# Re-timing of the setup phase's key bursts: the feature/value plan, the first batch's mask and label work, the score-bias load and the row sums

A Trainium2 kernel in Tile, reviewed for correctness before it was run.

## The reference

~~~python
import numpy as np
import jax
import jax.numpy as jnp
def _softmax(x, axis=-1):
    return jax.nn.softmax(x, axis=axis)
def _gelu(x):
    return jax.nn.gelu(x, approximate=True)
def _silu(x):
    return jax.nn.silu(x)
def _sigmoid(x):
    return jax.nn.sigmoid(x)
def _layernorm(x, axis=-1, eps=1e-05):
    m = jnp.mean(x, axis=axis, keepdims=True)
    v = jnp.var(x, axis=axis, keepdims=True)
    return (x - m) / jnp.sqrt(v + eps)
def _scatter_add(tgt, idx, src, axis=0):
    return tgt.at[idx].add(src)
def _segment_sum(src, seg, n):
    return jax.ops.segment_sum(src, seg, n)
kernel_name = 'mk_cond_seq_d1_seqx_r2_a43de0'
def setup_inputs(seed: int=0):
    np.random.seed(seed)
    _w = jnp.asarray
    def _rec_inputs():
        import jax
        import jax.numpy as jnp
        _rk = jax.random.key(seed)
        x = 1.648e-05 + 1 * jax.random.normal(jax.random.fold_in(_rk, 1), (16, 512, 512), jnp.float32)
        _lenS = 512 - jax.random.randint(jax.random.fold_in(_rk, 7), (16,), 0, max(1, 512 // 4) + 1, jnp.int32)
        _lenS2 = 512 - jax.random.randint(jax.random.fold_in(_rk, 8), (16,), 0, max(1, 512 // 4) + 1, jnp.int32)
        cond_1024 = 0.00191187 + 0.999416 * jax.random.normal(jax.random.fold_in(_rk, 11), (16, 512), jnp.float32)
        _validS = jnp.arange(512)[None, :] < _lenS[:, None]
        _validS2 = jnp.arange(512)[None, :] < _lenS2[:, None]
        _causal = jnp.tril(jnp.ones((512, 512), dtype=bool))
        mask_BxSxSx11_ik0 = jnp.where(jnp.ones((16, 512, 512, 11), dtype=bool), 0, 1).astype(jnp.int32)
        return (x, cond_1024, mask_BxSxSx11_ik0)
    x, cond_1024, mask_BxSxSx11_ik0 = _rec_inputs()
    def _L0_cond_setup():
        import jax, jax.numpy as jnp
        import numpy as np
        NONGT = 20
        H = 16
        NEG = -9000000000000000.0
        def _gat_attention(self_feat, cond_adj, label_bias, Wq, bq, Wk, bk, Wout, bout):
            B, N, F = self_feat.shape
            ng = min(NONGT, N)
            dh = F // H
            kv = self_feat[:, :ng]
            qh = (self_feat @ Wq.T + bq).reshape(B, N, H, dh)
            kh = (kv @ Wk.T + bk).reshape(B, ng, H, dh)
            aff = jnp.einsum('bnhd,bmhd->bnhm', qh, kh) * (1.0 / np.sqrt(dh))
            mask = cond_adj[:, :, None, :] > 0
            aff = jnp.where(mask, aff, NEG) + label_bias[:, :, None, :]
            w = jax.nn.softmax(aff, axis=-1)
            out_t = jnp.einsum('bnhm,bmf->bnhf', w, kv)
            out = jnp.einsum('bnhf,hgf->bnhg', out_t, Wout) + bout.reshape(H, F // H)
            return out.reshape(B, N, F)
        def _forward(v, q, adj, W_self, b_self, w_bias, b_bias, Wq, bq, Wk, bk, Wout, bout):
            adj_f = adj.astype(jnp.float32)
            exp_v = v
            row_zero = exp_v.sum(-1) == 0
            q_exp = jnp.where(row_zero[..., None], 0.0, q[:, None, :])
            vcq = jnp.concatenate([exp_v, q_exp], axis=-1)
            self_feat = vcq @ W_self.T + b_self
            output = self_feat
            for d in range(2):
                A = adj_f if d == 0 else jnp.swapaxes(adj_f, 1, 2)
                A = A[:, :, :NONGT, :]
                cond = A.sum(-1)
                vb = A @ w_bias + b_bias
                output = output + _gat_attention(self_feat, cond, vb, Wq[d], bq[d], Wk[d], bk[d], Wout[d], bout[d])
            rel = jax.nn.relu(output)
            return exp_v + rel
        key = jax.random.key(seed)
        ks = jax.random.split(key, 8)
        B, N, L, F, Q = (128, 36, 11, 512, 512)
        IN = F + Q
        s = 0.02
        return {'v': jax.random.normal(ks[0], (B, N, F), jnp.float32), 'q': jax.random.normal(ks[1], (B, Q), jnp.float32), 'adj': jax.random.randint(ks[2], (B, N, N, L), 0, 2, jnp.int32), 'W_self': jax.random.normal(ks[3], (F, IN), jnp.float32) * s, 'b_self': jnp.zeros((F,), jnp.float32), 'w_bias': jax.random.normal(ks[4], (L,), jnp.float32) * s, 'b_bias': jnp.zeros((), jnp.float32), 'Wq': jax.random.normal(ks[5], (2, F, F), jnp.float32) * s, 'bq': jnp.zeros((2, F), jnp.float32), 'Wk': jax.random.normal(ks[6], (2, F, F), jnp.float32) * s, 'bk': jnp.zeros((2, F), jnp.float32), 'Wout': jax.random.normal(ks[7], (2, H, F // H, F), jnp.float32) * s, 'bout': jnp.zeros((2, F), jnp.float32)}
    _L0_cond_all = _L0_cond_setup()
    _L0_cond_in = {k: v for k, v in _L0_cond_all.items() if k in ('W_self', 'b_self', 'w_bias', 'b_bias', 'Wq', 'bq', 'Wk', 'bk', 'Wout', 'bout')}
    del _L0_cond_all
    return {'x': x, 'cond_1024': cond_1024, 'mask_BxSxSx11_ik0': mask_BxSxSx11_ik0, 'L0_cond_W_self': _L0_cond_in['W_self'], 'L0_cond_b_self': _L0_cond_in['b_self'], 'L0_cond_w_bias': _L0_cond_in['w_bias'], 'L0_cond_b_bias': _L0_cond_in['b_bias'], 'L0_cond_Wq': _L0_cond_in['Wq'], 'L0_cond_bq': _L0_cond_in['bq'], 'L0_cond_Wk': _L0_cond_in['Wk'], 'L0_cond_bk': _L0_cond_in['bk'], 'L0_cond_Wout': _L0_cond_in['Wout'], 'L0_cond_bout': _L0_cond_in['bout']}
def reference(x, cond_1024, mask_BxSxSx11_ik0, L0_cond_W_self, L0_cond_b_self, L0_cond_w_bias, L0_cond_b_bias, L0_cond_Wq, L0_cond_bq, L0_cond_Wk, L0_cond_bk, L0_cond_Wout, L0_cond_bout):
    import jax
    import jax.numpy as jnp
    def _L0_cond_ref(v, q, adj, W_self, b_self, w_bias, b_bias, Wq, bq, Wk, bk, Wout, bout):
        import jax, jax.numpy as jnp
        import numpy as np
        NONGT = 20
        H = 16
        NEG = -9000000000000000.0
        def _gat_attention(self_feat, cond_adj, label_bias, Wq, bq, Wk, bk, Wout, bout):
            B, N, F = self_feat.shape
            ng = min(NONGT, N)
            dh = F // H
            kv = self_feat[:, :ng]
            qh = (self_feat @ Wq.T + bq).reshape(B, N, H, dh)
            kh = (kv @ Wk.T + bk).reshape(B, ng, H, dh)
            aff = jnp.einsum('bnhd,bmhd->bnhm', qh, kh) * (1.0 / np.sqrt(dh))
            mask = cond_adj[:, :, None, :] > 0
            aff = jnp.where(mask, aff, NEG) + label_bias[:, :, None, :]
            w = jax.nn.softmax(aff, axis=-1)
            out_t = jnp.einsum('bnhm,bmf->bnhf', w, kv)
            out = jnp.einsum('bnhf,hgf->bnhg', out_t, Wout) + bout.reshape(H, F // H)
            return out.reshape(B, N, F)
        def _forward(v, q, adj, W_self, b_self, w_bias, b_bias, Wq, bq, Wk, bk, Wout, bout):
            adj_f = adj.astype(jnp.float32)
            exp_v = v
            row_zero = exp_v.sum(-1) == 0
            q_exp = jnp.where(row_zero[..., None], 0.0, q[:, None, :])
            vcq = jnp.concatenate([exp_v, q_exp], axis=-1)
            self_feat = vcq @ W_self.T + b_self
            output = self_feat
            for d in range(2):
                A = adj_f if d == 0 else jnp.swapaxes(adj_f, 1, 2)
                A = A[:, :, :NONGT, :]
                cond = A.sum(-1)
                vb = A @ w_bias + b_bias
                output = output + _gat_attention(self_feat, cond, vb, Wq[d], bq[d], Wk[d], bk[d], Wout[d], bout[d])
            rel = jax.nn.relu(output)
            return exp_v + rel
        return _forward(v, q, adj, W_self, b_self, w_bias, b_bias, Wq, bq, Wk, bk, Wout, bout)
    x = _L0_cond_ref(x, cond_1024, mask_BxSxSx11_ik0, L0_cond_W_self, L0_cond_b_self, L0_cond_w_bias, L0_cond_b_bias, L0_cond_Wq, L0_cond_bq, L0_cond_Wk, L0_cond_bk, L0_cond_Wout, L0_cond_bout)
    return x
_drawn_inputs = setup_inputs
def setup_inputs(seed=0):
    import zlib
    import numpy as np
    out = dict(_drawn_inputs(seed))
    spreads = {'L0_cond_b_self': (0.0, 0.1),
     'L0_cond_bq': (0.0, 0.1),
     'L0_cond_bk': (0.0, 0.1),
     'L0_cond_bout': (0.0, 0.1)}
    factors = {}
    for name, (base, spread) in spreads.items():
        noise = np.random.default_rng([zlib.crc32(name.encode()), seed]).standard_normal(out[name].shape)
        drawn = base * np.exp(spread * noise) if base else spread * noise
        out[name] = jnp.asarray(drawn.astype(out[name].dtype))
    for name, factor in factors.items():
        out[name] = (out[name] * factor).astype(out[name].dtype)
    return out
~~~

## The kernel before

This version passed the check below.

Parts that the change does not touch are left out, as marked.

~~~python
from contextlib import ExitStack
import concourse.bass as bass
import concourse.tile as tile
from concourse import mybir
from concourse._compat import with_exitstack
F32 = mybir.dt.float32
I32 = mybir.dt.int32
BF16 = mybir.dt.bfloat16
AF = mybir.ActivationFunctionType
ALU = mybir.AluOpType
AX = mybir.AxisListType
P = 128
NEG = -9000000000000000.0
@with_exitstack
def gat_kernel(
    ctx: ExitStack,
    tc: tile.TileContext,
    xT,
    xn,
    xkvT,
    qT,
    adj,
# ... lines 23 to 34 left out
):
    nc = tc.nc
    B, F, N = xT.shape
    NG, L = adj.shape[4], adj.shape[5]
    H, DH = 16, 32
    C = F // P
    HL = P // DH
    NT = N // P
    BM = B * NG
    S = 2 * NG
    W = H * S
    ND = NG - 1
    WD = H * 2 * ND
    R = P // HL
    ORDERED = [(2 * j + k, 2 * a + l) for j, l in ((0, 0), (1, 0), (1, 1), (0, 1)) for k in range(2) for a in range(2)]
    HA = 2
    RA = P // HA
    HH = H // HA
    UW = WD // C
    FW = W // C
    NH = N // 2
    NE = NG // 2
    HN = NH - NE
    HF = F // 2
    MW = 16
    RW = NG - MW
    SCALE = float(1.0 / DH**0.5)
    PSUM = bass.MemoryType.PSUM
    DRAM = bass.MemoryType.DRAM
    const = ctx.enter_context(tc.tile_pool(name="const", bufs=1))
    dram = ctx.enter_context(tc.tile_pool(name="dram", bufs=1, space=DRAM))
    load = ctx.enter_context(tc.tile_pool(name="load", bufs=2))
    sfp = ctx.enter_context(tc.tile_pool(name="sfp", bufs=3))
    msk = ctx.enter_context(tc.tile_pool(name="msk", bufs=2))
    acc = {}
    own = ctx.enter_context(tc.tile_pool(name="ps_own", bufs=1, space=PSUM))
    ps_v, ps_u = (own.tile([P, 512], F32, name=f"ps_{n}") for n in "vu")
    def bank(name, at=0):
        if at % C > 1:
            return (ps_u, ps_v)[at % C - 2]
        return acc["pool"].tile([P, 512], F32, tag="acc", name=name)
    ctx.enter_context(tc.manual_schedule())
    ws_v = const.tile([P, C, F], F32, name="ws_v")
    ws_s = const.tile([P, 4, 2, F // 2], F32, name="ws_s")
    qw = const.tile([P, C, 32], F32, name="qw")
    bo = const.tile([P, C], F32, name="bo")
    wb_sb = const.tile([P, L], F32, name="wb_sb")
    bb_sb = const.tile([P, 1], F32, name="bb_sb")
    kvn = const.tile([P, C, BM], F32, name="kvn")
    qd = const.tile([P, 2, 32], F32, name="qd")
    g01 = const.tile([P, 2, C * C, UW], F32, name="g01")
    zero = const.tile([P, P], F32, name="zero")
    cq_d = dram.tile([B, H, 2, NG], F32, name="cq_d")
    vw_d = dram.tile([2, C, BM, P], F32, name="vw_d")
    bd_d = dram.tile([C, B, 32, 2, P], F32, name="bd_d")
    g_d = dram.tile([C * C, P, B - 2, WD // C], F32, name="g_d")
    nz_d = dram.tile([B, N], F32, name="nz_d")
# ... lines 92 to 95 left out
    def load_x(b, ks):
        if b not in xs:
            own = {"tag": "x", "bufs": 3} if b % C < C - 1 else {"tag": "x3", "bufs": 1}
            xs[b] = (load if b % C < C - 1 else xsum).tile([P, C, N], F32, name=f"x{b}", **own)
        at = slice(ks[0], ks[-1] + 1)
        nc.sync.dma_start(xs[b][:, at], xT[b].rearrange("(c p) n -> p c n", p=P)[:, at])
    def load_xn(b, h):
        t = xns[b, h] = load.tile([P, 2, F], F32, tag="xn", name=f"xn{b}_{h}")
        nc.sync.dma_start(t, xn[b].rearrange("(p j) f -> p j f", j=4)[:, 2 * h : 2 * h + 2])
    def load_adj(b, h):
        if b not in adjs:
            adjs[b] = load.tile([P, C, S * L], I32, tag="adj", name=f"adj{b}", bufs=1)
        at = bass.ts(h, 2)
        nc.sync.dma_start(adjs[b][:, at], adj[b, :, at].rearrange("p t d m l -> p t (d m l)"))
    def load_cq(b):
        cqs[b] = load.tile([P, HA, FW], F32, tag="cq", name=f"cq{b}", bufs=1)
# ... lines 112 to 119 left out
    def load_values(b):
        vds[b] = work.tile([P, HA, 2, P], F32, tag="vd", name=f"vd{b}")
# ... lines 122 to 133 left out
    def blocks(_):
        bb, vv = value_blocks()
        for d in range(2):
            nc.sync.dma_start(bb[:, bass.ts(d, MW), 0], vv[d, :, :MW])
    def shared_blocks(_):
        bb, vv = value_blocks()
        for e in range(HL):
            for d in range(2):
                at, w = e * 2 * RW + d * RW, bass.ts(e, DH)
                nc.sync.dma_start(bb[:, at : at + RW, 1, w], vv[d, :, MW:, w])
    def row_sum(b, j):
        if b not in rss:
            rss[b] = msk.tile([P, 4], F32, tag="rs", name=f"rs{b}")
        t = xns[b, j // 2]
        nc.scalar.activation(t[:, j % 2], t[:, j % 2], AF.Identity, accum_out=rss[b][:, j : j + 1])
    def row_flag(b):
        t = held[0] = msk.tile([P, 4], F32, tag="nz4", name=f"nz4_{b}")
# ... lines 151 to 153 left out
    def load_nz(b):
        nzs[b] = load.tile([P, N], F32, tag="nz", name=f"nz{b}")
        nc.sync.dma_start(nzs[b], nz_d[b : b + 1].partition_broadcast(P))
    def row_sums(b):
        held_sums[b] = load.tile([P, 2, F], F32, tag="xn", name=f"rx{b}")
# ... lines 159 to 182 left out
    def new_self(b):
        sfs[b] = sfp.tile([P, C, N], F32, tag="sf", name=f"sf{b}")
# ... lines 185 to 199 left out
    def place(b, kind, n):
        if b:
            return xsum.tile([P, 2, HN], F32, tag=f"{kind}{n}", name=f"{kind}{b}_{n}")
        if kind not in early:
            early[kind] = sfp.tile([P, C, N], F32, tag="sf", name=f"early_{kind}")
# ... lines 205 to 237 left out
    def feature_copy(b, n):
        t = us[b, n] = xsum.tile([P, 2, HN], F32, tag=f"f{n}", name=f"f{b}_{n}")
        nc.scalar.copy(t, side(ps_u))
    def feature_second(b):
        t = us[b, 2] = xsum.tile([P, 2, HN], F32, tag="f2", name=f"f{b}_2")
# ... lines 243 to 259 left out
    def label_sums(b):
        if b not in prods:
            prods[b] = msk.tile([P, C * S, L + 1], F32, tag="prod", name=f"prod{b}", bufs=1)
        return prods[b]
    def labels(b, rows=slice(0, C * S)):
        return adjs[b].rearrange("p t (m l) -> p (t m) l", l=L)[:, rows]
    def first_mask_mul(h):
        rows = bass.ts(h, 2 * S)
        p = label_sums(0)[:, rows, :L]
        nc.scalar.copy(p, labels(0, rows))
        nc.gpsimd.tensor_mul(p, p, wb_sb.unsqueeze(1).to_broadcast([P, 2 * S, L]))
    def first_mask_count(h):
        rows = bass.ts(h, 2 * S)
        mask_count(0, rows)
# ... lines 274 to 279 left out
    def mask_count(b, rows=slice(0, C * S)):
        if b not in conds:
            conds[b] = msk.tile([P, C * S], F32, tag="cond", name=f"cond{b}", bufs=1)
# ... lines 283 to 285 left out
    def mask_sum(b, rows=slice(0, C * S)):
        if rows.start == 0:
            sums[b, "mask"] = msk.tile([P, C * S], F32, tag="add", name=f"add{b}", bufs=1)
        nc.vector.tensor_reduce(sums[b, "mask"][:, rows], prods[b][:, rows], AX.X, ALU.add)
    def mask_spread(b, units=(0, 1), halves=range(HA)):
        at = slice(units[0], units[-1] + 1)
        if b not in both:
            both[b] = msk.tile([P, 2, C, S], F32, tag="both", name=f"both{b}")
# ... lines 294 to 310 left out
    def key_sum(b, n):
        t = sums[b, "t", n] = xsum.tile([P, 2, HA, UW], F32, tag=f"k{n}", name=f"k{b}_{n}")
# ... lines 313 to 318 left out
    def self_sum(b, n):
        t = sums[b, "s", n] = xsum.tile([P, 2, NH], F32, tag=f"s{n}", name=f"s{b}_{n}")
# ... lines 321 to 352 left out
    def bias_difference(b):
        t = diffs[b] = load.tile([P, FW], F32, tag="cqd", name=f"cqd{b}", bufs=1)
        nc.gpsimd.tensor_sub(t, cqs[b][:, 1], cqs[b][:, 0])
    def score_part(b, n):
        return xsum.tile([P, C, FW], F32, tag=f"u{n}", name=f"u{b}_{n}")
# ... lines 358 to 363 left out
    def unit(b, i, l):
        t = soft_w[b, i, l] = soft.tile([P, C, FW], F32, tag=f"s{i}{l}", name=f"s{b}_{i}{l}", bufs=1)
# ... lines 366 to 383 left out
    def unit_sum(b, i, l):
        sm = us[b, "sum", i, l] = soft.tile([P, 32], F32, tag=f"sm{i}{l}", name=f"sm{b}_{i}{l}", bufs=1)
# ... lines 386 to 390 left out
    def unit_turn(b, i, l):
        if b not in wts:
            wts[b] = work.tile([P, 2, HA, W], F32, tag="wt", name=f"wt{b}", bufs=2)
# ... lines 394 to 424 left out
    def relu(b, a):
        outs[b, a] = work.tile([P, HA, N], F32, tag=f"o{a}", name=f"o{b}_{a}")
# ... lines 427 to 433 left out
    with tc.tile_pool(name="setup", bufs=1) as sp, tc.tile_pool(
        name="ps_acc", bufs=2, space=PSUM
    ) as acc["pool"], tc.tile_pool(name="ps_s", bufs=2, space=PSUM) as ps_s:
        wo_sb = sp.tile([P, 2, C, F], F32, name="wo_sb")
        kvT = sp.tile([P, C, BM], F32, name="kvT")
        wq_sb = sp.tile([P, 2, C, F], F32, name="wq_sb")
        khD = sp.tile([P, 2 * C, B * ND], F32, name="khD")
        q_sb = sp.tile([P, C, B], F32, name="q_sb")
        bs_sb = sp.tile([P, C], F32, name="bs_sb")
        bk_sb = sp.tile([P, 2, C], F32, name="bk_sb")
        bq_sb = sp.tile([P, 2, C], F32, name="bq_sb")
        bo_sb = sp.tile([P, 2, C], F32, name="bo_sb")
        bqw = sp.tile([P, 2, C], F32, name="bqw")
        bqbd = sp.tile([P, 2, C, DH], F32, name="bqbd")
        ones = sp.tile([P, P], F32, name="ones")
        br_sb = load.tile([P, N], F32, tag="nz", name="br_sb")
        ws_q = load.tile([P, C, F], F32, tag="x", name="ws_q", bufs=3)
        wk_sb = [sfp.tile([P, C, F], F32, tag="sf", name=f"wk{d}") for d in range(2)]
        with tc.tile_pool(name="setup_k", bufs=1) as sk:
            xkv = sk.tile([P, C, BM], F32, name="xkv")
            nzk = sk.tile([P, BM], F32, name="nzk")
            rsk = sk.tile([P, BM], F32, name="rsk")
            nc.vector.memset(ones, 1.0)
            ps_q = ps_s.tile([P, 2, 512], F32, tag="s", name="ps_q4")
# ... lines 458 to 460 left out
            mean = sk.tile([P, HL, P], BF16, name="mean")
# ... lines 462 to 519 left out
            ps = ps_s.tile([P, 2, 512], F32, tag="s", name="ps_q")
            BQ = BM // HL
# ... lines 522 to 525 left out
            flags = sk.tile([P, BQ], BF16, name="flags")
# ... lines 527 to 531 left out
                        ws_q[:, k].rearrange("p (c a x) -> p a c x", a=HL, x=DH)[:, a],
                        start=(k == 0), stop=(k == C - 1),
                    )
            nc.vector.transpose(qw.rearrange("p c x -> p (c x)"), ps_q[:, 0, :P])
            for q in range(HL):
                nc.tensor.matmul(ps[:, 1, bass.ts(q, BQ)], mean[:, q], flags, start=True, stop=True)
            nc.scalar.copy(nzk, ps[:, 1, :BM])
            for fc in range(C):
                kv_terms(fc, 3)
            qps = []
            for fc in range(C):
                qp = sk.tile([P, B, NG], F32, tag="qp", name=f"qp{fc}", bufs=4)
                engine = nc.gpsimd if fc else nc.vector
                engine.tensor_mul(
                    qp, nzk.rearrange("p (b m) -> p b m", m=NG),
                    qw[:, fc, :B].unsqueeze(2).to_broadcast([P, B, NG]),
                )
                qps.append(qp.rearrange("p b m -> p (b m)"))
                nc.vector.scalar_tensor_tensor(
                    kvT[:, fc], kv_ps[fc][:, :BM], bs_sb[:, fc : fc + 1], qps[fc], ALU.add, ALU.add
                )
            for fc in (2, 0, 1, 3):
                nc.vector.tensor_add(kvn[:, fc], kv_ps[fc][:, :BM], qps[fc])
            nc.gpsimd.tensor_sub(qd, qw[:, :2], qw[:, 2:])
            row_sums(0)
            def key_rows(d, jc):
                n = (0, 2, 1, 3).index(jc)
                if (d, n) == (0, 0):
                    ps = ps_s.tile([P, 2, 512], F32, tag="s", name="ps_k")[:, 0]
                else:
                    ps = bank(f"ps_k{d}{jc}", d + 2 * n)
                for k in range(C):
                    for a in range(HL):
                        nc.tensor.matmul(
                            ps[bass.ts(a, R), :BM], wk_sb[d][:, k, bass.ds(n * P + a * R, R)], kvT[:, k],
                            start=(k == 0), stop=(k == C - 1),
                        )
                p3 = ps[:, :BM].rearrange("p (b m) -> p b m", m=NG)
                kh0 = msk.tile([P, B], F32, tag="kh0", name=f"kh0{d}{jc}", bufs=4)
                nc.scalar.activation(kh0, p3[:, :, 0], AF.Identity, bias=bk_sb[:, d, jc : jc + 1])
                nc.vector.scalar_tensor_tensor(
                    khD[:, d * C + jc].rearrange("p (b m) -> p b m", m=ND), p3[:, :, 1:],
                    bk_sb[:, d, jc : jc + 1], kh0.unsqueeze(2).to_broadcast([P, B, ND]),
                    ALU.add, ALU.subtract,
                )
            def bias_terms(d, c):
                t = sp.tile([P, F], F32, tag="full", name=f"bqt{d}{c}", bufs=2)
                nc.vector.scalar_tensor_tensor(
                    t, wq_sb[:, d, c], 1.0, br_sb, ALU.mult, ALU.mult, accum_out=bqw[:, d, c : c + 1],
                )
            def biases():
                nc.vector.tensor_add(bqw, bqw, bq_sb)
                for hl in range(HL):
                    nc.vector.tensor_scalar(
                        bqbd[bass.ts(hl, DH), :, :, hl], bqw[bass.ts(hl, DH)], SCALE, None, ALU.mult
                    )
                nc.vector.tensor_add(bo, bo_sb[:, 0], bo_sb[:, 1])
                nc.vector.tensor_add(bo, bo, bs_sb)
        with tc.tile_pool(name="setup_g", bufs=4) as sg:
            def bias_scores(d):
                ps = bank(f"ps_c{d}", 2 + d)
                for c in range(C):
                    nc.tensor.matmul(
                        ps[bass.ts(c, DH), : B * ND], bqbd[:, d, c], khD[:, d * C + c],
                        start=True, stop=True,
                    )
                if d == 0:
                    stages["c"] = load.tile([P, 2, F], F32, tag="xn", name="c")
                    nc.gpsimd.tensor_copy(
                        stages["c"][:, :, :BM].rearrange("p d (b m) -> p d b m", m=NG)[:, :, :, 0],
                        bb_sb.unsqueeze(2).to_broadcast([P, 2, B]),
                    )
                t = stages["c"][:, d, :BM]
                nc.scalar.activation(
                    t.rearrange("p (b m) -> p b m", m=NG)[:, :, 1:],
                    ps[:, : B * ND].rearrange("p (b m) -> p b m", m=ND), AF.Identity, bias=bb_sb,
                )
                for c in range(C):
                    nc.sync.dma_start(
                        cq_d[:, bass.ts(c, HL), d].rearrange("b h m -> h b m"),
                        t[c * DH : c * DH + HL].rearrange("p (b m) -> p b m", m=NG),
                    )
            def values(t, ds, k):
                rows = min(P, BM - t * P)
                if k == 0:
                    held[1 + t // 2] = bank(f"ps_v{t}{ds[0]}")
                ps = held[1 + t // 2]
                for i, d in enumerate(ds):
                    for a in range(rows // R):
                        nc.tensor.matmul(
                            ps[bass.ds(i * rows + a * R, R)], kvT[:, k, bass.ds(t * P + a * R, R)], wo_sb[:, d, k],
                            start=(k == 0), stop=(k == C - 1),
                        )
                if k == C - 1:
                    v = sp.tile([P, F], F32, tag="full", name=f"v{t}{ds[0]}", bufs=2)
                    nc.vector.tensor_copy(v, ps)
                    for i, d in enumerate(ds):
                        nc.sync.dma_start(
                            vw_d[d, :, bass.ds(t * P, rows)].rearrange("c r w -> r c w"),
                            v[bass.ds(i * rows, rows)].rearrange("p (c w) -> p c w", c=C),
                        )
            stages = {}
            def weight_differences(hg):
                low, high = (wq_sb[:, :, hg, bass.ts(j, HF)] for j in range(2))
                nc.gpsimd.tensor_sub(low, high, low)
            def keys(runs):
                pairs = [ps_s.tile([P, 2, 512], F32, tag="s", name=f"ps_g{runs[0]}{i}") for i in range(2)]
                at = 0
                for at_g, d, lo, hi in runs:
                    fc, hg = ORDERED[at_g]
                    n = (hi - lo) * ND
                    for hl in range(HL):
                        r = bass.ts(hl, DH)
                        for a in range(HA):
                            nc.tensor.matmul(
                                pairs[hl // 2][bass.ts(a, RA), hl % 2, at : at + n],
                                wq_sb[r, d, hg, bass.ds(fc * P + a * RA, RA)],
                                khD[r, d * C + hg, lo * ND : hi * ND], start=True, stop=True,
                            )
                    at += n
                at = 0
                for at_g, d, lo, hi in runs:
                    n = (hi - lo) * ND
                    if at_g not in stages:
                        stages[at_g] = sg.tile([P, B - 2, HL, 2, ND], F32, tag="st", name=f"st{at_g}")
                    st = stages[at_g]
                    for half in range(2):
                        of = pairs[half][:, :, at : at + n].rearrange("p h (b m) -> p h b m", m=ND)
                        to = st[:, max(lo - 2, 0) : hi - 2, bass.ts(half, 2), d].rearrange("p b h m -> p h b m")
                        evictions = [(to, of[:, :, max(2 - lo, 0) :])]
                        if lo == 0:
                            to = g01[:, :, at_g].rearrange("p b (h d m) -> p h b d m", d=2, m=ND)
                            evictions.append((to[:, bass.ts(half, 2), :, d], of[:, :, :2]))
                        for to, of in evictions:
                            if half == 0:
                                nc.scalar.activation(to, of, AF.Copy, scale=SCALE)
                            else:
                                nc.vector.tensor_scalar(to, of, SCALE, None, ALU.mult)
                    at += n
                    if d == 1 and hi == B:
                        nc.sync.dma_start(g_d[at_g], st)
            def features(n):
                if n == 1:
                    new_self(0)
                feature_product(0, n, (1, 2, 5))
                if n in (2, 3, 5):
                    feature_join(0, *{2: (0, 0, 1), 5: (1, 1, 3), 3: (0, 1, 2)}[n])
                else:
                    feature_early(*{1: (1, 0, 0), 6: (2, 0, 1), 7: (3, 1, 1)}[n])
            steps = {
                "b": [(biases, ())],
                "c": [(bias_scores, (d,)) for d in range(2)],
                "n": [(row_flags, (b,)) for b in range(2)],
                "l": [(load_nz, (b,)) for b in range(2)],
                "f": [(features, (n,)) for n in (1, 2, 6, 7, 5, 3)],
                "v": [(values, (t, (d,), k)) for t in range(2) for d in range(2) for k in range(C)],
                "w": [(values, (2, (0, 1), k)) for k in range(C)],
            }
            plan = "bvv nvv vv lccw vv f f nvv lvv f f vv vv ww fw f".split()
            blocks_of = [(at_g, d, i) for at_g in range(C * C) for d in range(2) for i in range(B)]
            NB = -(-len(blocks_of) * ND // 512)
            while any((n + 1) * len(blocks_of) // NB - n * len(blocks_of) // NB > 512 // ND for n in range(NB)):
                NB += 1
            bursts = []
            for n in range(NB):
                runs = []
                for at_g, d, i in blocks_of[n * len(blocks_of) // NB : (n + 1) * len(blocks_of) // NB]:
                    if runs and runs[-1][:2] == (at_g, d):
                        runs[-1] = (at_g, d, runs[-1][2], i + 1)
                    else:
                        runs.append((at_g, d, i, i + 1))
                bursts.append(runs)
            rest = [(d, 2 * a + l) for l in range(2) for d in range(2) for a in range(2)]
            first = None
            for n, runs in enumerate(bursts):
                for i in range(len(rest)):
                    if i < (4 if n == 0 else 1) or any((d, ORDERED[at_g][1]) == rest[0] for at_g, d, _, _ in runs):
                        key_rows(*rest.pop(0))
                keys(runs)
                if rest:
                    for d in range(2):
                        bias_terms(d, (0, 2, 1, 3)[n])
                    if n == 1:
                        weight_sums()
                    if n in (2, 3):
                        for m in (2 * n - 3, 2 * n - 2):
                            x_sum(0, m)
                    continue
                first = n if first is None else first
                for kind in plan[n - first] if n - first < len(plan) else ():
                    f, args = steps[kind].pop(0)
                    f(*args)
                if n in (5, 6):
                    weight_differences(2 * n - 9)
                if n == 6:
                    first_mask_mul(0)
                if n == 7:
                    first_mask_count(0)
                if n == 9:
                    first_mask_sum(0)
                    load_cq(0)
                if n == 8:
                    row_sums(1)
                if 9 < n < 12:
                    mask_spread(0, (0,), (n - 10,))
                if n == 13:
                    first_mask_mul(1)
                if n == 14:
                    first_mask_count(1)
                if n == 15:
                    first_mask_sum(1)
                if 15 < n < 18:
                    mask_spread(0, (1,), (n - 16,))
    ps_loop = ctx.enter_context(tc.tile_pool(name="ps_loop", bufs=1, space=PSUM))
    xsum = ctx.enter_context(tc.tile_pool(name="xsum", bufs=1))
    soft = ctx.enter_context(tc.tile_pool(name="soft", bufs=1))
    work = ctx.enter_context(tc.tile_pool(name="work", bufs=1))
    ps_a, ps_w, ps_e = (ps_loop.tile([P, 2, 512], F32, name=f"ps_{n}") for n in "awe")
    units = ((0, 0), (1, 0), (1, 1), (0, 1))
    steps = {
        "Lx1": lambda b: load_x(b, (0, 1)), "Lx2": lambda b: load_x(b, (2, 3)),
        "Lxn1": lambda b: load_xn(b, 0), "Lxn2": lambda b: load_xn(b, 1),
        "Ladj1": lambda b: load_adj(b, 0), "Ladj2": lambda b: load_adj(b, 1),
        "Lk11": lambda b: load_keys(b, 0), "Lk21": lambda b: load_keys(b, 1),
        "Lk22": lambda b: load_keys(b, 2), "Lt3": lambda b: load_keys(b, 3),
        "clear": clear_blocks, "own": blocks, "shared": shared_blocks, "Lv": load_values, "Lcq": load_cq, "Snz": store_nz, "Lnz": load_nz,
        "rs12": lambda b: [row_sum(b, j) for j in (0, 1)], "rs34": lambda b: [row_sum(b, j) for j in (2, 3)],
        "fl": row_flag,
        "cu1": lambda b: feature_copy(b, 1), "u2s": feature_second, "cu3": lambda b: feature_copy(b, 3),
        "cfin": feature_third, "sd": lambda b: feature_seed(b, 0), "j11": lambda b: feature_join(b, 0, 0, 1),
        "sc": lambda b: feature_seed(b, 1), "j22": lambda b: feature_join(b, 1, 1, 3),
        "j12": lambda b: feature_join(b, 0, 1, 2), "nself": new_self,
        "seedA": seed_scores, "seedD": seed_masks, "seedE": seed_rest, "cqd": bias_difference,
        "u1": first_part, "u2p": lambda b: masked_part(b, 2), "u3p": lambda b: masked_part(b, 3),
        "soW": lambda b: seed_out(b, 0), "soE": lambda b: seed_out(b, 1), "OUT": attend,
        "reluW": lambda b: relu(b, 0), "reluE": lambda b: relu(b, 1),
        "lab": mask_mul, "cnt": mask_count, "msc": mask_bias, "lsum": mask_sum, "spread": mask_spread,
    }
    for n in range(1, 8):
        steps[f"f{n}"] = lambda b, n=n: feature_product(b, n)
        steps[f"P{n}"] = lambda b, n=n: score_product(b, n)
    for n in range(1, 5):
        steps[f"xs{n}"] = lambda b, n=n: x_sum(b, n)
        steps[f"S{n}"] = lambda b, n=n: self_sum(b, n)
        steps[f"T{n}"] = lambda b, n=n: key_sum(b, n)
        steps[f"St{n - 1}"] = lambda b, n=n: store(b, n - 1)
        steps[f"res{n - 1}"] = lambda b, n=n: residual(b, n - 1)
    for i, l in units:
        for name, f in (
            ("c", unit), ("mx", unit_max), ("sb", unit_sub), ("ex", unit_exp), ("sr", unit_sum),
            ("nm", unit_normal), ("tr", unit_turn),
        ):
            steps[f"{name}{i + 1}{l + 1}"] = lambda b, f=f, i=i, l=l: f(b, i, l)
    made = {
        0: "Lx1 Lx2 Lxn1 Lxn2 rs12 rs34 fl Snz Lnz xs1 xs2 xs3 xs4 f1 f2 f3 f4 f5 f6 f7 cu1 u2s cu3 cfin sd j11 sc "
        "j22 j12 nself Ladj1 Ladj2 lab cnt msc lsum spread Lcq Lk11 Lk21 Lk22 Lt3 T2 S1 S2 cqd T1 S3 T4",
        1: "Lx1 Lx2 Lxn1 Lxn2 rs12 rs34 fl Snz Lnz Lk11 Lk21 Lk22 Lt3",
    }
    made = {(name, b) for b, names in made.items() for name in names.split()}
    order = """
        S3:0 sr21:1 P1:0 Lv:1 reluW:2 S2:0 tr11:1 Lcq:-1 reluE:2 sr12:1 f1:-1 nm21:1 Lt3:-1 u1:0 cnt:-1 seedE:0
        Lk21:-1 res3:2 seedD:0 P6:0 cu1:-1 Lk22:-1 nm12:1 lab:-1 tr21:1 St3:2 P2:0 xs1:-1 u2p:0 Lk11:-1 tr12:1
        cqd:-1 res1:2 P5:0 c11:0 xs2:-1 St1:2 mx11:0 sb11:0 res0:2 P7:0 ex11:0 xs4:-1 Ladj1:-2 sd:-1 f6:-1 u3p:0
        msc:-1 rs34:-2 St0:2 sr11:0 S4:0 P4:0 Ladj2:-2 nself:-1 c22:0 rs12:-2 xs3:-1 u2s:-1 nm11:0 soW:1 lsum:-1
        f2:-1 Lxn1:-3 fl:-2 res2:2 P3:0 Snz:-2 Lxn2:-3 c21:0 spread:-1 T2:-1 j11:-1 mx21:0 sc:-1 f7:-1 Lx2:-2
        T1:-1 c12:0 mx22:0 T4:-1 f5:-1 mx12:0 cu3:-1 St2:2 sb22:0 Lx1:-2 f4:-1 ex22:0 j22:-1 sb12:0 sr22:0 f3:-1
        soE:1 sb21:0 ex12:0 nm22:0 OUT:1 ex21:0 j12:-1 cfin:-1 seedA:-1 S1:-1 tr22:0 Lnz:-2
    """
    order = [(name, int(back)) for name, back in (step.split(":") for step in order.split())]
    moved = """
        sb21:0/c12:0 seedA:1/j22:1 nm22:0/nm21:0 tr22:0/tr21:0 clear:0/Lxn1:3 own:0/S3:1 S2:1/S3:1 shared:0/u2p:1 Lv:0/u2p:1
    """
    moved = [[(name, int(b)) for name, b in (step.split(":") for step in pair.split("/"))] for pair in moved.split()]
    last = B - 1
    ends = {}
    def plain_grid(i, js):
        if i == 0:
            return part(grid(ps_a), js)
        t = (ps_u, ps_v)[js[0] // 2].rearrange("p (x s) -> p x s", s=NH)[:, :, :FW]
        return t[:, js[0] % 2 : js[-1] % 2 + 1]
    def fourth_keys():
        t = ends["keys"] = xsum.tile([P, 2, HA, UW], F32, tag="k2", name="k_last")
        nc.gpsimd.tensor_sub(t, key_block(last, 2), key_block(last, 3))
    def full_bias(i, l, tag):
        t = ends["full", i, l] = xsum.tile([P, C, FW], F32, tag=tag, name=f"full{i}{l}")
        nc.gpsimd.tensor_add(by_head(t), by_head(over_groups(cqs[last][:, l])), mask_of(last, i))
    def seed_plain(i, l, js=range(C)):
        nc.scalar.copy(plain_grid(i, js), part(ends["full", i, l], js))
    def plain_scores(i, l, groups=range(C)):
        for j in groups:
            to = plain_grid(i, (j,)).rearrange("p j (x m) -> p j x m", m=NG)
            for f in range(2):
                rows = self_block(last, i, f)
                keys = ends["keys"] if (f, l) == (0, 1) else key_block(last, f if l == 0 else 2)
                for k in range(2):
                    for a in range(HA):
                        nc.tensor.matmul(
                            to[bass.ts(a, RA), 0, :, 1:], rows[:, k, bass.ts(j, RA)],
                            keys[:, k, a].rearrange("p (x m) -> p x m", m=ND),
                            start=False, stop=(f, k) == (1, 1), skip_group_check=True,
                        )
    def part(t, js):
        return t[:, js[0] : js[-1] + 1]
    def plain_max(i, l, js=range(C)):
        if (i, l) not in ends:
            ends[i, l] = soft.tile([P, C, FW], F32, tag=f"s{i}{l}", name=f"last{i}{l}", bufs=1)
            ends["max", i, l] = soft.tile([P, C, 2 * HL], F32, tag=f"sm{i}{l}", name=f"max{i}{l}", bufs=1)
        of = plain_grid(i, js).rearrange("p j (x m) -> p j x m", m=NG)
        mx = part(ends["max", i, l], js)
        nc.vector.tensor_reduce(mx, of, AX.X, ALU.max)
        to = part(ends[i, l], js).rearrange("p j (x m) -> p j x m", m=NG)
        nc.vector.tensor_sub(to, of, mx.unsqueeze(3).to_broadcast([P, len(js), 2 * HL, NG]))
    def plain_exp(i, l, js=range(C)):
        t = part(ends[i, l], js).rearrange("p j w -> p (j w)")
        nc.scalar.activation(t, t, AF.Exp)
    def plain_rows(i, l, js):
        return part(ends[i, l], js).rearrange("p j (x m) -> p (j x) m", m=NG)
    def plain_sum(i, l, js=range(C)):
        sm = part(ends["max", i, l], js).rearrange("p j x -> p (j x)")
        nc.vector.tensor_reduce(sm, plain_rows(i, l, js), AX.X, ALU.add)
        nc.vector.reciprocal(sm, sm)
    def plain_normal(i, l, js=range(C), engine=nc.gpsimd):
        t = plain_rows(i, l, js)
        sm = part(ends["max", i, l], js).rearrange("p j x -> p (j x)")
        engine.tensor_mul(t, t, sm.unsqueeze(2).to_broadcast([P, len(js) * 2 * HL, NG]))
    def plain_turn(i, l, js=range(C)):
        if last not in wts:
            wts[last] = work.tile([P, 2, HA, W], F32, tag="wt", name=f"wt{last}", bufs=2)
        t, to = plain_rows(i, l, js), wts[last][:, i, l]
        nc.vector.transpose(to[:, js[0] * P : (js[-1] + 1) * P], t[:, :, :MW])
        nc.vector.transpose(to[:, W * 4 // 5 :][:, js[0] * 32 : (js[-1] + 1) * 32], t[:, :, MW:])
    def end_banks(a, c, i):
        if c == 0:
            return [(ps_w, ps_e)[a][:, :, :NH].rearrange("p g (x n) -> p g x n", n=32)]
        if i == 0:
            return [(ps_w, ps_e)[a][:, :, bass.ds(NH, P)].rearrange("p g (x n) -> p g x n", n=32)]
        if a == 0:
            return [ps_a[:, :, :P].rearrange("p g (x n) -> p g x n", n=32)]
        return [t[:, :P].rearrange("p (g x n) -> p g x n", g=1, n=32) for t in (ps_u, ps_v)]
    def end_parts(a, c, i, t):
        of = turned(t[:, a * HA + c])
        of = of if c == 0 else of[:, :, bass.ts(i, C)]
        banks = end_banks(a, c, i)
        return zip(banks, [of] if len(banks) == 1 else [of[:, :1], of[:, 1:]])
    def end_sum(n):
        if "sum" not in ends:
            ends["sum"] = load.tile([P, C, N], F32, tag="x", name="end_sum", bufs=3)
        nc.gpsimd.tensor_add(ends["sum"][:, n], sfs[last][:, n], xs[last][:, n])
    def seed_end(a, c, i=0):
        n = a * HA + c
        for to, of in end_parts(a, c, i, ends["sum"] if c else sfs[last]):
            nc.scalar.activation(to, of, AF.Identity, bias=bo[:, n : n + 1])
    def attend_end(c, units):
        lo, n = units[0], len(units)
        heads = wts[last][:, lo : lo + n, c, : W * 4 // 5].rearrange("p i (j e n) -> p i j e n", j=C, n=32)
        rests = wts[last][:, lo : lo + n, c, W * 4 // 5 :].rearrange("p i (j n) -> p i j n", n=32)
        def mm(q, to, lhs, rhs):
            a, g = q // HA, q % HA
            bank = ((ps_u, ps_v)[g] if a else ps_a[:, g]) if lo else (ps_w, ps_e)[a][:, g]
            nc.tensor.matmul(
                bank[to, bass.ds(NH * (c - lo), n * P)].rearrange("p (i j n) -> p i j n", i=n, n=32),
                lhs, rhs, start=False, stop=True, skip_group_check=True,
            )
        for q in range(HL):
            r = bass.ts(q, 32)
            mm(q, slice(0, P), vds[last][r, c, 1], rests[r])
        for e in range(HL):
            for q in range(HL):
                r = bass.ts(q, 32)
                mm(q, bass.ts(e, DH), vds[last][r, c, 0, bass.ts(e, DH)], heads[r, :, :, e])
    def end_out():
        if "out" not in ends:
            ends["out"] = load.tile([P, C, N], F32, tag="x", name="end_out", bufs=3)
# ... lines 905 to 924 left out
    def new_outs(b):
        if (b, 0) not in outs:
            t = sfp.tile([P, C, N], F32, tag="sf", name=f"o{b}")
# ... lines 928 to 939 left out
    with tc.manual_schedule():
# ... lines 941 to 966 left out
        def go(names):
            for name in names.split():
                name, back = name.split(":")
                steps[name](last - int(back))
        first, second = (0, 1), (2, 3)
# ... lines 972 to 1042 left out
def kernel(**inputs):
# ... lines 1044 to 1050 left out
    B, N, F = x.shape
    NG = 20
    NE, NH = NG // 2, N // 2
# ... lines 1054 to 1077 left out
    for name, a in host.items():
        a = np.ascontiguousarray(a)
        arrays[f"in_{name}"] = a
        args.append(nc.dram_tensor(f"in_{name}", a.shape, mybir.dt.from_np(a.dtype), kind="ExternalInput").ap())
    args.append(nc.dram_tensor("out_T", (B, F, N), F32, kind="ExternalOutput").ap())
# ... lines 1083 to 1088 left out
~~~

## The change

The setup phase interleaves small jobs between twenty bursts of key matmuls. This version starts the first half of batch 0's mask work earlier, from burst 4, and finishes its second half later, in bursts 17 to 19. It swaps one feature product with a pair of value products and brings the second row-sum step one burst forward. The aim is to fill idle gaps on ScalarE, GpSimd and VectorE without changing any arithmetic.

~~~diff
--- before.py
+++ after.py
@@ -686,9 +686,9 @@
                 "f": [(features, (n,)) for n in (1, 2, 6, 7, 5, 3)],
                 "v": [(values, (t, (d,), k)) for t in range(2) for d in range(2) for k in range(C)],
                 "w": [(values, (2, (0, 1), k)) for k in range(C)],
             }
-            plan = "bvv nvv vv lccw vv f f nvv lvv f f vv vv ww fw f".split()
+            plan = "bvv nvv vv lccw vv f f nvv lvv f vv f vv ww fw f".split()
             blocks_of = [(at_g, d, i) for at_g in range(C * C) for d in range(2) for i in range(B)]
             NB = -(-len(blocks_of) * ND // 512)
             while any((n + 1) * len(blocks_of) // NB - n * len(blocks_of) // NB > 512 // ND for n in range(NB)):
                 NB += 1
@@ -722,27 +722,27 @@
                     f, args = steps[kind].pop(0)
                     f(*args)
                 if n in (5, 6):
                     weight_differences(2 * n - 9)
+                if n == 4:
+                    first_mask_mul(0)
+                if n == 5:
+                    first_mask_count(0)
                 if n == 6:
-                    first_mask_mul(0)
-                if n == 7:
-                    first_mask_count(0)
-                if n == 9:
                     first_mask_sum(0)
                     load_cq(0)
-                if n == 8:
+                if 6 < n < 9:
+                    mask_spread(0, (0,), (n - 7,))
+                if n == 7:
                     row_sums(1)
-                if 9 < n < 12:
-                    mask_spread(0, (0,), (n - 10,))
-                if n == 13:
+                if n == 11:
                     first_mask_mul(1)
-                if n == 14:
+                if n == 12:
                     first_mask_count(1)
-                if n == 15:
+                if n == 17:
                     first_mask_sum(1)
-                if 15 < n < 18:
-                    mask_spread(0, (1,), (n - 16,))
+                if n > 17:
+                    mask_spread(0, (1,), (n - 18,))
     ps_loop = ctx.enter_context(tc.tile_pool(name="ps_loop", bufs=1, space=PSUM))
     xsum = ctx.enter_context(tc.tile_pool(name="xsum", bufs=1))
     soft = ctx.enter_context(tc.tile_pool(name="soft", bufs=1))
     work = ctx.enter_context(tc.tile_pool(name="work", bufs=1))
~~~

## The check

The check is the build for the chip, then a run in the instruction-level simulator with its race detector on. The run must end, and the outputs must be finite and agree with the reference within bounds. The ways it can end:

A. it passes
B. a data race: two accesses to the same memory (SBUF, PSUM or DRAM) that nothing orders, a PSUM bank conflict among them
C. a semaphore race: a wait that different increments can meet, or an increment or clear that is not ordered with a wait and can change what the wait sees
D. deadlock or hang: instructions wait on each other for ever, whether the build finds the cycle, the simulator stops, or the run times out
E. NaN or inf turns up in an output or on the way
F. wrong values: finite, but they differ from the reference by more than the check allows
G. a read of memory that was never written or still holds another tile's data, or an access out of bounds
H. the build refuses the kernel: no space, an operand or instruction that the hardware rules do not allow, or a check of the builder such as low-precision accumulation
I. the chip stops the program with an error

## The review, before the run

The change moves only the position of calls, so the question is whether each producer is still traced before its consumer. That needs the burst numbers.

**Burst count.** `blocks_of` has 16·2·16 = 512 entries and ND = 19, so NB starts at 19. 512/19 gives bursts of up to 27 blocks, above 512 // 19 = 26, so NB becomes 20 and n runs 0 to 19.

**Where the plan starts.** `rest` has 8 entries. Burst 0 pops 4, and bursts 1 to 4 pop one each, because hg 1 and 3 first appear at at_g 8, around burst 10. Bursts 0 to 3 take `continue`, so `first` = 4. The plan has 16 words and covers n = 4 to 19. Burst 4 is `bvv`, 5 is `nvv`, 6 is `vv`, 7 is `lccw`.

**cq_d, the least trusted place.**
- The only visible writer is `bias_scores(d)`, through `nc.sync.dma_start(cq_d[:, bass.ts(c, HL), d]...)`. Both calls are the two `c` letters of `lccw`, in burst 7.
- The reader for batch 0 is `load_cq(0)`. It followed `first_mask_sum(0)` under `if n == 9`, two bursts after the writes.
- The diff removes the `if n == 7` and `if n == 9` lines, so `load_cq(0)` now stands under `if n == 6`.
- Burst 6 runs only `vv` from the plan, so no byte of `cq_d` has been written when the load is traced. `biases` ran in burst 4, but it fills `bqbd`, not `cq_d`.
- Dependency tracking cannot repair this. It follows trace order, so the later stores can only be made to wait for the load (write after read).
- - `cq_d` is a DRAM tile, first written in burst 7. The load therefore reads a tile with no writer, whose memory would hold NaN.
- `("Lcq", 0)` is listed in `made[0]`, so the loop's `Lcq` is not meant to reload batch 0. Its `cqs[0]` feeds the score seeds and `bias_difference`.

**Mask work, first half.** Mul, count and sum are in bursts 4, 5, 6, and spread is in 7 and 8. Producer order holds. `adjs[0]` must already exist; no load of it is visible in the burst loop, so it comes from earlier setup or `weight_sums` in burst 1. `prod`, `cond`, `add` and `both` are first allocations for batch 0. Safe.

**Mask work, second half.** Mul 11, count 12, sum 17, spread 18 and 19 with halves 0 and 1. `n > 17` yields exactly n − 18 in {0, 1}. `mask_sum` with a nonzero row start reuses `sums[0, "mask"]`, allocated in burst 6. Safe.

**xn slots.** The order is `rx0`, `c`, `rx1`. In burst 7 the plan runs before `row_sums(1)`, so `c` still precedes `rx1`. `row_flags(0)` in burst 5 precedes the reuse of `rx0`, and `row_flags(1)` is in burst 11. Safe.

**Accumulator banks.** The `w` group opens in burst 7 and closes in 18, holding one of the two `acc` slots. Value group t=1, d=1 now opens in burst 14 and closes in 16, with feature product 7 between. That would exhaust `acc` only if the product took a slot there. The loop runs the same function after that pool has closed, and `feature_copy` reads `ps_u`, so the products appear to use the owned banks. A small doubt remains because the body is hidden.

**Plan counts.** v 16, w 4, f 6, c 2, n 2, l 2, b 1: each list is consumed exactly. Shapes, dtypes and numerics are untouched.

The early load is a definite ordering fault. It should show first as a read of a never-written tile. If the DMA is let through, it shows as NaN in batch 0's scores. A builder check could also name it.

Chances: A 3%, B 2%, C 1%, D 4%, E 25%, F 3%, G 56%, H 5%, I 1%.

Forecast: G.

## The result

The version produced NaN or inf.

~~~text
NonfiniteError: cq_d_86 has 20480 nan elements, 100%
~~~

## The repair

A later version passed the same check. Against the failing version:

~~~diff
--- before.py
+++ after.py
@@ -723,18 +723,19 @@
                     f(*args)
                 if n in (5, 6):
                     weight_differences(2 * n - 9)
                 if n == 4:
                     first_mask_mul(0)
                 if n == 5:
                     first_mask_count(0)
                 if n == 6:
                     first_mask_sum(0)
+                if n == 9:
                     load_cq(0)
                 if 6 < n < 9:
                     mask_spread(0, (0,), (n - 7,))
                 if n == 7:
                     row_sums(1)
                 if n == 11:
                     first_mask_mul(1)
                 if n == 12:
                     first_mask_count(1)
~~~

## Why

**The fault.** The diff removes the lines `if n == 7:`, `first_mask_count(0)` and `if n == 9:` that stood between the mask product and the mask sum. The mask sum was meant to move from burst 9 to burst 6. `load_cq(0)` stood under the same condition, so it moved too:

`if n == 6:` / `first_mask_sum(0)` / `load_cq(0)`

That call fills the bias tile `cqs[0]`, and by its name and use it does so from the DRAM tile `cq_d`. Its full body is left out, but the tool's message names `cq_d`.

**The order of events.** There are 16·2·16 = 512 blocks. NB starts at 19 and becomes 20, because 27 blocks would exceed 512 // 19 = 26. Bursts therefore run from n = 0 to 19.

`rest` holds eight entries. Burst 0 pops four and bursts 1 to 4 pop one each. Bursts 0 to 3 take `continue`, so `first` is 4.

The plan words then fall as follows: `bvv` at 4, `nvv` at 5, `vv` at 6, `lccw` at 7. The two `c` letters are `bias_scores(0)` and `bias_scores(1)`. These hold the only printed writes to `cq_d`, in `nc.sync.dma_start(cq_d[:, bass.ts(c, HL), d]...`.

So the load is issued in burst 6 and the first store in burst 7. Dependencies follow the order of the code. The tracker can make the later store wait for the load, but it cannot give the load a writer that does not yet exist.

**The message.** Never-written memory is filled with NaN. Nothing had written any of `cq_d`, so everything read from it was NaN: `cq_d_86 has 20480 nan elements, 100%`. The figure of 100% fits a wholly unwritten tensor, though by itself it does not rule out a bad value computed upstream. NaN from `bias_scores` would have had to pass through its staging tile first.

The count needs care. `cq_d` itself has 16·16·2·20 = 10,240 elements. The load's tile is `[P, HA, FW]`, with FW = 640/4 = 160, which is 40,960 elements. One of its two halves is 128·160 = 20,480. That fits a read that repeats source elements and is issued per half, but the lines that would show it are left out.

**The repair.** It adds one line, `if n == 9:`, above `load_cq(0)`. The load returns to the burst it had in the passing version, two bursts after both `bias_scores` calls. This cures the fault: the load now follows its writers in the code, so the read-after-write order can be made. It does not merely silence the check.

Every other printed line of the re-timing is the same in the repaired version: the plan string, the earlier first mask half, the later second half and the moved `row_sums(1)`. That version passed, so none of them caused this failure.

**What is not settled.** The message does not say which instruction raised the error. A load in burst 8, also after the writers, should serve as well (not run).

## On a chip

It would do harm on a chip: the load would be issued before the stores that fill `cq_d`, so batch 0 would get whatever bytes that DRAM held as its score biases. The result could be silently wrong and finite, with no error. This rests on the order of calls in the code; no chip run is shown.

## The review in hindsight

The review found the cause: "Burst 6 runs only `vv` from the plan, so no byte of `cq_d` has been written when the load is traced." Counting the bursts and placing `lccw` at burst 7 decided it.

The letter was wrong. The review forecast G at 56% and gave E 25%, while the run reported NaN, which is E. The slip is in "It should show first as a read of a never-written tile." That assumed the simulator reports such a read of this DRAM tile as never written, not as NaN. The same review had said earlier that the memory "would hold NaN".

Here the never-written DRAM tile `cq_d` showed as NaN.

The doubt about the `acc` slots and the assumption that `adjs[0]` already exists were not behind this failure: the repaired version keeps that code and passed.

## What to carry to other kernels

When a step moves to an earlier trip, list every call under the same condition and check each one's producer, not only the call the move is about. Here a DRAM load moved along with a mask sum and passed ahead of its stores. Turn letter-coded plans into trip numbers and compare each writer's trip with its reader's, because dependency tracking follows code order and cannot reverse it. In this simulator, a load of a never-written DRAM tile showed up as NaN.
